# A change to a kernel

A Trainium2 kernel in raw Bass. Each change is traced through the code before it is run; then its result is given, and at the end why.

## The inputs

From the reference program:

~~~python
kernel_name = 'mk_adj_preln_d2_adj_256_422be1'
~~~

The reference program's inputs, by name, type and shape:

~~~text
x: float32 [64, 256, 256]
adj: float32 [64, 256, 256]
L0_gnn_W: float32 [256, 256]
L0_gnn_b: float32 [256]
L1_gnn_w_se: float32 [3, 256]
L1_gnn_b_se: float32 [3]
L1_gnn_conv1_w: float32 [256, 256, 1]
L1_gnn_bn1_g: float32 [256]
L1_gnn_bn1_b: float32 [256]
L1_gnn_bn1_m: float32 [256]
L1_gnn_bn1_v: float32 [256]
L1_gnn_conv2_w: float32 [256, 256, 17]
L1_gnn_bn2_g: float32 [256]
L1_gnn_bn2_b: float32 [256]
L1_gnn_bn2_m: float32 [256]
L1_gnn_bn2_v: float32 [256]
L1_gnn_w_msg: float32 [256, 256]
L1_gnn_b_msg: float32 [256]
L1_gnn_w_ih: float32 [768, 512]
L1_gnn_b_ih: float32 [768]
L1_gnn_w_hh: float32 [768, 256]
L1_gnn_b_hh: float32 [768]
~~~

## The kernel

This version passes the check below. Parts that the changes do not touch are left out, as marked.

~~~python
import math
from contextlib import ExitStack
import numpy as np
import concourse.bass as bass
from concourse import mybir
F32 = mybir.dt.float32
F32R = mybir.dt.float32r
ACT = mybir.ActivationFunctionType
ALU = mybir.AluOpType
AX_X = mybir.AxisListType.X
NT = 80
NF = NT // 2
TILE = 64
EPS = 1e-5
TINY = 1e-30
def bins():
    return [(0, False), (NF, False)] + [(f, im) for f in range(1, NF) for im in (False, True)]
def spectrum_rows(s, inverse=False):
    out = []
    for f, im in bins():
        v = -np.sin(2 * np.pi * f * s / NT) if im else np.cos(2 * np.pi * f * s / NT)
        out.append(v * ((1.0 if f in (0, NF) else 2.0) / NT) if inverse else v)
# ... lines 23 to 29 left out
GT_COLUMNS = sum(end - first for first, end in REACHED)
def idft_table():
# ... lines 32 to 34 left out
    out = np.concatenate([g[64 * q:64 * q + 64, first + 8:end + 8] for q, (first, end) in enumerate(REACHED)], axis=1)
    return np.concatenate([out, out]).astype(np.float32)
def tap_table():
    k = np.arange(17) - 8
    out = np.zeros((7, 17, 4, 20, 7))
    for r, (f, im) in enumerate(bins()):
        re, imag = np.cos(2 * np.pi * k * f / NT), np.sin(2 * np.pi * k * f / NT)
        v = re if f in (0, NF) else imag - re if im else -imag - re
        for o in range(7):
            out[o, :, r // 20, r % 20, o] = v
    of = np.repeat(np.eye(7), 17, axis=0)
    return np.ascontiguousarray(np.concatenate([out.reshape(119, 560), of], axis=1).astype(np.float32))
class Place:
    def __init__(self, nc, at):
        self.nc, self.at = nc, at
    def __call__(self, name, shape, dt=F32):
        t = self.nc.alloc_sbuf_tensor_at(name, shape, dt, offset=self.at)
        self.at += -(-4 * math.prod(shape[1:]) // 32) * 32
        return t
    def hl(self, name, shape):
        return [self(f"{name}{h}", shape, F32R) for h in "hl"]
class Engine:
    def __init__(self, e):
        self.e, self.past = e, {}
    def wait_ge(self, sem, v):
        if v > self.past.get(sem.name, 0):
            self.past[sem.name] = v
            self.e.wait_ge(sem, v)
def mm3(lhs, rhs, o, first, last, pairs):
    n = 3 * len(pairs)
    i = 0
    for l, r in pairs:
        for a, c in ((0, 0), (0, 1), (1, 0)):
            yield lhs[a][l], rhs[c][r], o, first and i == 0, last and i == n - 1
            i += 1
def multiply(e, steps):
    for l, r, o, start, stop in steps:
# ... lines 72 to 83 stand in the diff
def gnn_kernel(nc, x, adj, adjt, w0t, w1mt, wset, wgt, w2r, bc, cols, ftab, gtab, ttab, eye, out):
    NB = x.shape[0]
    NP, NG = NB // 2, NB // 4
    NW = -(-256 // 7)
    UNITS = 2 * -(-NW // 3)
    x_v = x.rearrange("b (t p) c -> b p t c", p=128)
    adj_v = adj.rearrange("b (t p) m -> b p t m", p=128)
    adjt_v = adjt.rearrange("b (t p) m -> b p t m", p=128)
    blocked = "(p n) (j i) (h q k) -> p h q i n j k"
    out_v = out.rearrange(blocked, n=2, i=32, h=2, k=32)
    x2_d = nc.dram_tensor("x2_d", (NB, 256, 256), F32, kind="Internal").ap()
    xh_d = nc.dram_tensor("xh_d", (128, 2, NF // 2, NG, 64), F32, kind="Internal").ap()
    xn_d = nc.dram_tensor("xn_d", (NP, 128, 2, 2, 256), F32, kind="Internal").ap()
    x2_v = x2_d.rearrange(blocked, n=2, i=32, h=2, k=32)
    y_d = nc.dram_tensor("y_d", (NB, 4 * NT, 256), F32, kind="Internal").ap()
    nm_d = nc.dram_tensor("nm_d", (NB, 128, 512), F32, kind="Internal").ap()
    with ExitStack() as ctx:
        S = {n: ctx.enter_context(nc.semaphore(n)) for n in NAMES}
        P = [ctx.enter_context(nc.psum_tensor(f"P{i}", [128, 512], F32)) for i in range(8)]
        keep = Place(nc, -(-nc.sbuf_base // 64) * 64)
# ... lines 104 to 106 left out
        gt = keep("gt", [128, GT_COLUMNS])
# ... lines 108 to 110 left out
        third = Place(nc, keep.at)
        taps = keep("taps", [119, NW, 256])
        wg = third.hl("wg", [128, 6, 768])
        third = Place(nc, keep.at)
# ... lines 115 to 119 left out
        p1, p2, p3 = Place(nc, keep.at), Place(nc, keep.at), Place(nc, keep.at)
        ft = p1("ft", [128, 2 * NT])
# ... lines 122 to 128 left out
        half = p1("half", [128, 4])
        guard = p1("guard", [128, 4])
        s2t = p1("s2t", [119, NW])
# ... lines 132 to 136 left out
        p1.at = spectra_at = keep.at + 40960
# ... lines 138 to 140 left out
        at = [p1(f"at{i}", [128, 512]) for i in range(7)]
        x2 = [p1(f"x2{i}", [128, 2, 256]) for i in range(2)]
        uvf = p1("uvf", [128, 2, 256])
        stage = Place(nc, p1.at)
# ... lines 145 to 147 left out
        ones = stage("ones", [128, 128])
        diag = stage("diag", [128, 6, 128])
        s1r = stage("s1r", [128, 256])
        s2r = stage("s2r", [128, 7 * NW])
        s2m = stage("s2m", [119, NW, 7])
        ms = p1.hl("ms", [128, 2, 256])
        ax = p1.hl("ax", [128, 512])
        nm = p1("nm", [128, 512])
        uvh = p1("uvh", [128, 2, 256], F32R)
        uv = p1("uv", [128, 2, 256], F32R)
        tcm = p1("tcm", [128, 2, 512])
        h1 = [p1(f"h1{i}", [128, 2, 256]) for i in range(2)]
        af = p1("af", [128, 512])
        xst = [p1(f"xst{i}", [128, 2, NT, 16]) for i in range(2)]
        wf.append(p2("wf1", [128, 20, 2, 256]))
        assert p2.at == spectra_at
# ... lines 164 to 171 stand in the diff
        yt = [p3(f"yt{i}", [128, 5, 128]) for i in range(4)]
        nmx = [p3.hl(f"nmx{i}", [128, 2, 512]) for i in range(2)]
        xct = [p3(f"xct{i}", [128, 2, 256]) for i in range(2)]
        xcx = [p3.hl(f"xcx{i}", [128, 2, 2, 256]) for i in range(2)]
        oo = [p3(f"oo{i}", [128, 2, 2, 256]) for i in range(2)]
        tr = p3("tr", [128, 512])
        tz = p3("tz", [128, 512])
        gn = p3("gn", [128, 512])
        nn = p3("nn", [128, 512])
        ot = p3("ot", [128, 2, 256])
        x2l = [p3(f"x2l{i}", [128, 2, 2, 256]) for i in range(2)]
        DFT, OUT0, NMP, DIST, AG, SXN, CM1, CM0 = range(8)
        TURNS = NB + 11
        def loaded(b, ring):
            return 16 * (b // ring + 1)
# ... lines 187 to 197 left out
        def load_adjt(e, b):
            e.wait_ge(S["ah"], b - 1)
            e.wait_ge(S["am"], b - 6)
            e.e.dma_start(at[b % 7][:, :].rearrange("p (t m) -> p t m", t=2), adjt_v[b]).then_inc(
                S[f"lat{b % 2}"], 16)
        def store_spectra(e, k):
            g, c, r = k // 4, k % 2, k % 4 // 2
            e.wait_ge(S[f"xe{c}"], 4 * g + 4)
            e.e.dma_start(xh_d[:, c, r * NF // 4:(r + 1) * NF // 4, g, :],
                          xst[g % 2][:, c, r * NF:(r + 1) * NF, :].rearrange("p (q s) t -> p q (s t)", s=4)).then_inc(
# ... lines 208 to 237 left out
        def spectrum_out(e, b, c):
# ... lines 239 to 242 left out
            for half in "ab":
                e.wait_ge(S[f"sx{half}{g % 2}"], 32 * (g // 2))
            e.e.copy(dst, src).then_inc(S[f"xe{c}"], 1)
# ... lines 246 to 250 left out
        def first_scalar(e, i):
            if live(i, 5):
# ... lines 253 to 257 left out
                e.e.copy(xx[0][:, :], xt[:, :]).then_inc(S["xxhi"], 1)
# ... lines 259 to 272 left out
                    t = e.e.activation(xn[:, n, :], x2[b % 2][:, n, :], ACT.Relu,
                                       bias=m[:, 38 + n:39 + n], scale=m[:, 36 + n:37 + n])
                t.then_inc(S["xn"], 1)
            if live(i, 2):
                b = i - 2
                e.wait_ge(S["agg"], b + 1)
                e.wait_ge(S["out0"], b)
                e.e.copy(ag[0][:, :], P[AG][:, :]).then_inc(S["aghi"], 1)
            if live(i, 6):
                b = i - 6
                e.wait_ge(S["dist"], b + 1)
                e.wait_ge(S["axlo"], b)
                e.e.activation(af[:, :], P[DIST][:, :], ACT.Exp, scale=2.0).then_inc(S["af"], 1)
            if live(i, 5):
                b = i - 5
# ... lines 288 to 294 stand in the diff
                e.e.activation(uvf[64:96, 0, :], P[SXN][64:96, 0:256], ACT.Square,
                               bias=bse[64:96, :]).then_inc(S["uvf"], 1)
            if live(i, 7):
                spectrum_out(e, i - 7, 0)
            if live(i, 6):
                b = i - 6
                e.wait_ge(S["am"], b + 1)
                e.wait_ge(S["nmp"], b)
                e.e.copy(ax[0][:, :], af[:, :]).then_inc(S["axhi"], 1)
            if live(i, 7):
                spectrum_out(e, i - 7, 1)
            if i < NB + 2 and live(i, 6):
                relu(e, i - 6)
            if live(i, 7):
                b = i - 7
                e.wait_ge(S["nmp"], b + 1)
                e.wait_ge(S["snm"], 16 * b)
                e.e.copy(nm[:, :], P[NMP][:, :]).then_inc(S["nm"], 1)
# ... lines 313 to 321 left out
            if live(i, 4):
# ... lines 323 to 326 left out
                e.e.copy(xt[:, :], P[SXN][:, :]).then_inc(S["xt"], 1)
# ... lines 328 to 333 left out
        def agg_low(e, b):
            e.wait_ge(S["aghi"], b + 1)
            e.wait_ge(S["out0"], b)
            e.e.tensor_tensor(ag[1][:, :], P[AG][:, :], ag[0][:, :], ALU.subtract).then_inc(S["aglo"], 1)
        def first_vector(e, i):
            if live(i, 6):
# ... lines 340 to 344 left out
                e.wait_ge(S["bm_in"], 16)
# ... lines 346 to 348 left out
            if live(i, 5):
# ... lines 350 to 354 left out
                e.e.tensor_tensor(xx[1][:, :], P[SXN][:, :], xx[0][:, :], ALU.subtract).then_inc(S["xxlo"], 1)
# ... lines 356 to 368 left out
            if live(i, 1):
# ... lines 370 to 372 left out
                e.wait_ge(S["eye2_in"], 16)
                e.e.tensor_tensor(ah[b % 2][:, :], at[b % 7][:, :], eye2[:, :], ALU.add).then_inc(S["ah"], 1)
            if i == 2:
                agg_low(e, 0)
                e.wait_ge(S["chi"], 1)
                e.e.tensor_tensor(w0[1][:, :, :], st_w0[:, :, :], w0[0][:, :, :], ALU.subtract).then_inc(S["clo"], 1)
            if live(i, 3):
# ... lines 380 to 385 left out
                e.wait_ge(S["b0_in"], 16)
# ... lines 387 to 419 left out
            if live(i, 6):
# ... lines 421 to 423 left out
                e.e.scalar_tensor_tensor(out=ms[1][:, :, :], in0=tcm[:, :, 256:512], scalar=0.0, in1=ms[0][:, :, :],
                                         op0=ALU.max, op1=ALU.subtract).then_inc(S["mslo"], 1)
# ... lines 426 to 447 left out
        def moments(e, m, base, done):
            mv = m[:, base + 12:base + 16].rearrange("p (t s) -> p s t", t=2)
            e.e.tensor_tensor(m[:, base + 16:base + 18], guard[:, 0:2], mv[:, 0, :], ALU.subtract)
            e.e.tensor_tensor(m[:, base + 18:base + 20], guard[:, 2:4], mv[:, 1, :], ALU.add).then_inc(done, 1)
        def first_gpsimd(e, i):
            if live(i, 4):
# ... lines 454 to 458 left out
                e.e.tensor_tensor(m[:, 36:38], m[:, 58:60], half[:, 0:2], ALU.pow).then_inc(S["rs1"], 1)
                e.wait_ge(S["rs1"], b + 1)
                e.e.tensor_tensor(m[:, 38:40], m[:, 56:58], m[:, 36:38], ALU.mult).then_inc(S["n1b"], 1)
            if live(i, 1):
# ... lines 463 to 468 left out
                e.e.tensor_tensor(m[:, 26:30], m[:, 18:22], half[:, 0:4], ALU.pow).then_inc(S["rs0"], 1)
# ... lines 470 to 475 left out
            if live(i, 10, NW):
                j = i - 10
                e.wait_ge(S[f"tap{j % 2}"], loaded(j, 2))
                e.wait_ge(S["s2t"], 2)
                n = 17 * parts(j)
                e.e.tensor_scalar(taps[0:n, j, :], taps[0:n, j, :], s2t[0:n, j:j + 1], None,
                                  ALU.mult).then_inc(S["taps"], 1)
            if live(i, 6):
# ... lines 484 to 486 left out
                e.e.tensor_tensor(af[:, :], af[:, :], at[b % 7][:, :], ALU.mult).then_inc(S["am"], 1)
                e.wait_ge(S["axhi"], b + 1)
                e.wait_ge(S["nmp"], b)
                e.e.tensor_tensor(ax[1][:, :], af[:, :], ax[0][:, :], ALU.subtract).then_inc(S["axlo"], 1)
        def first_tensor(e, i):
            if live(i, 3):
# ... lines 493 to 498 left out
                for n in range(2):
                    t = multiply(e.e, mm3([{f: h[:, f * 256 + n * 128:f * 256 + n * 128 + 128] for f in range(2)}
# ... lines 501 to 504 left out
            if live(i, 7):
# ... lines 506 to 511 left out
                for d in range(2):
                    t = multiply(e.e, mm3([{m: h[:, m, d * 128:d * 128 + 128] for m in range(2)} for h in ms],
# ... lines 514 to 518 left out
            if live(i, 2):
# ... lines 520 to 523 left out
                for f in range(2):
                    for m in range(2):
                        t = e.e.matmul(P[AG][:, f * 256:f * 256 + 256], hd[b % 2][:, m, f * 128:f * 128 + 128],
                                       ah[b % 2][:, m * 256:m * 256 + 256], start=m == 0, stop=m == 1,
                                       skip_group_check=True)
                t.then_inc(S["agg"], 1)
            if live(i, 6):
                b = i - 6
                e.wait_ge(S["uv"], b + 1)
                e.wait_ge(S["af"], b)
                for m in range(2):
                    t = e.e.matmul(P[DIST][:, m * 256:m * 256 + 256], uv[0:96, 0, m * 128:m * 128 + 128],
                                   uv[0:96, 1, :], start=True, stop=True, skip_group_check=True)
                t.then_inc(S["dist"], 1)
            if live(i, 5):
                b = i - 5
                e.wait_ge(S["xxhi"], b + 1)
                e.wait_ge(S["xxlo"], b + 1)
                e.wait_ge(S["clo"], 3)
                multiply(e.e, mm3([{c: h[:, c, :] for c in range(2)} for h in wse],
                                  [{c: h[:, c * 256:c * 256 + 256] for c in range(2)} for h in xx],
                                  P[SXN][:, 0:256], True, True, [(0, 0), (1, 1)])).then_inc(S["s"], 1)
# ... lines 546 to 552 stand in the diff
                    e.wait_ge(S[f"xe{c}"], b)
                    for n in range(2):
                        t = e.e.matmul(P[k][:, n * 2 * NT:n * 2 * NT + 2 * NT], h1[b % 2][:, n, c * 128:c * 128 + 128],
                                       ft[:, :], start=True, stop=True, skip_group_check=True)
                    t.then_inc(S[f"dft{c}"], 1)
            if live(i, 5):
                b = i - 5
                for k, n, name, freed in ((CM1, 1, "cm1", "tcm1"), (CM0, 0, "cm0", "tcm0")):
                    e.wait_ge(S[freed], b)
                    multiply(e.e, mm3([{c: h[:, c * 256 + n * 128:c * 256 + n * 128 + 128] for c in range(2)}
                                       for h in xx],
                                      [{c: h[:, c, :] for c in range(2)} for h in w1m],
                                      P[k][:, :], True, True, [(0, 0), (1, 1)])).then_inc(S[name], 1)
            if live(i, 4):
                b = i - 4
                e.wait_ge(S["xn"], b + 1)
                e.wait_ge(S["ident_in"], 16)
# ... lines 570 to 587 left out
        def units_out(e, n):
            e.wait_ge(S["wevd"], min(n, EARLY))
            e.wait_ge(S["wev"], n - EARLY)
        def filter_unit(e, n):
            part = n // UNITS
            c, j0, turns = unit_parts(n)
            k = unit_bank(n)
            e.wait_ge(S["taps"], NW)
            e.wait_ge(S["tt_in"], 16)
            if n < ONE_BANK:
                e.wait_ge(S["aglo"], NB)
                e.wait_ge(S["wevd"], n)
            else:
                for name in ("aglo", "uvf", "xxlo", "tcm0", "tcm1"):
                    e.wait_ge(S[name], NB)
                units_out(e, max(n - 3, ONE_BANK))
            for m in range(turns):
                n_rows = 17 * parts(j0 + m)
                t = e.e.matmul(P[k][:, m * 140:m * 140 + 140], taps[0:n_rows, j0 + m, c * 128:c * 128 + 128],
                               tt_w[0:n_rows, part * 140:part * 140 + 140],
                               start=True, stop=True, skip_group_check=True)
            t.then_inc(S["unit"], 1)
        def unit_out(e, n):
# ... lines 611 to 617 stand in the diff
                src = P[unit_bank(n)][:, 0:140 * turns].rearrange("p (m r o) -> p m r o", m=turns, r=20)
            else:
                dst = wf[part % 2][:, :, c, 7 * j0:256]
                src = P[unit_bank(n)][:, 0:140].rearrange("p (r o) -> p r o", r=20)[:, :, 0:parts(j0)]
            if n < EARLY:
                e.e.tensor_copy(dst, src).then_inc(S["wevd"], 1)
            else:
                e.e.copy(dst, src).then_inc(S["wev"], 1)
        AHEAD = 4
        def units_in(f, chunk):
            part, m = f // 10, 2 * (f % 10) + chunk
            if part == 3 or m >= 18:
                return range(0)
            first = AHEAD if part == 0 else 0
            n = UNITS - first
            first += UNITS * (part + 1)
            return range(first + n * m // 18, first + n * (m + 1) // 18)
        def load_groups(e, q, first, end):
            for c in range(2):
                e.e.dma_start(xl[q % 2][:, 16 * c + first:16 * c + end, :],
                              xh_d[:, c, q, first:end, :]).then_inc(
# ... lines 639 to 645 left out
                load_groups(e, q, 0, NG - 1)
        def load_last_spectra(e):
            e.wait_ge(S["sxa1"], 32 * (NG // 2))
            for q in range(2):
                load_groups(e, q, NG - 1, NG)
        def load_spectra(e, q):
            for name in ("sxa0", "sxa1", "sxb0", "sxb1"):
                e.wait_ge(S[name], 32 * (NG // 2))
            e.wait_ge(S["xhi"], 2 * q - 2)
            e.wait_ge(S["xlo"], 2 * q - 2)
            load_groups(e, q, 0, NG)
        def spectra_loaded(e, f):
            e.wait_ge(S[f"lxh{f // 2 % 2}"], 32 * (f // 4 + 2))
        def bin_of(f):
            return xl[f // 2 % 2][:, :, 32 * (f % 2):32 * (f % 2) + 32].rearrange("p g (q t) -> p q g t", q=2)
        def by_group(t):
# ... lines 662 to 671 stand in the diff
            e.e.copy(by_group(xh[f % 3][0]), bin_of(f)).then_inc(S["xhi"], 1)
        def spectra_lo(e, f):
            h, l = xh[f % 3]
            e.wait_ge(S["xhi"], f + 1)
            e.wait_ge(S["frq"], 2 * f - 4)
            e.e.tensor_tensor(by_group(l), bin_of(f), by_group(h), ALU.subtract).then_inc(S["xlo"], 1)
        def weights_of(f):
            return wf[f // 10 % 2][:, 2 * (f % 10):2 * (f % 10) + 2, :, :]
        IN_PSUM = 31
        def first_part(f):
            return P[6 + f % 2][:, :].rearrange("p (c o) -> p c o", c=2)
# ... lines 683 to 693 stand in the diff
            if f >= IN_PSUM:
                if f >= IN_PSUM + 2:
                    e.wait_ge(S["wsum"], f - 2)
# ... lines 697 to 716 stand in the diff
                return
            e.wait_ge(S["wpart"], f + 1 - IN_PSUM)
            e.e.tensor_tensor(l[:, 0, :, :], first_part(f), h[:, 0, :, :], ALU.subtract)
            e.e.tensor_tensor(l[:, 1, :, :], weights_of(f)[:, 1, :, :], h[:, 1, :, :], ALU.subtract).then_inc(S["wlo"], 1)
        def main(chunk):
            return P[chunk]
        def common(chunk):
            return P[2 + chunk]
        def freq(e, f, chunk):
            n = 2 * f + chunk
            xb, wb = xh[f % 3], wh[f % 3]
            def product(o, q, k):
                return multiply(e.e, mm3([{c: x[:, q, c, 128 * chunk:128 * chunk + 128] for c in range(2)} for x in xb],
# ... lines 730 to 745 stand in the diff
            product(main(chunk)[:, 256:512], 0 if f else 1, 1).then_inc(S["frq"], 1)
        def common_out(e, f, chunk):
            n = 2 * f + chunk
            e.wait_ge(S["com"], n - 1)
            e.wait_ge(S["ye"], n - 1)
            e.e.mul(mt[chunk][:, :], common(chunk)[:, 0:256], 0.5).then_inc(S["mt"], 1)
        def freq_out(e, f, chunk):
            n = 2 * f + chunk
            e.wait_ge(S["frq"], n + 1)
            e.wait_ge(S[f"sy{n % 4}"], 16 * (n // 4))
            if f == 0:
                e.e.tensor_copy(yo[n % 4][:, :], main(chunk)[:, :]).then_inc(S["ye"], 1)
                return
            e.wait_ge(S["mt"], n - 1)
            e.e.tensor_tensor(yo[n % 4][:, :].rearrange("p (q o) -> p q o", q=2),
                              main(chunk)[:, :].rearrange("p (q o) -> p q o", q=2),
                              mt[chunk][:, :].unsqueeze(1).broadcast_to((128, 2, 256)),
                              ALU.add).then_inc(S["ye"], 1)
        def freq_store(e, f, chunk):
            n = 2 * f + chunk
            e.wait_ge(S["ye"], n + 1)
# ... lines 767 to 773 stand in the diff
            e.wait_ge(S["frq"], 2 * NF)
            e.wait_ge(S["idf"], b - 3)
            for n in (b // 32, b // 32 + 2):
                e.wait_ge(S[f"sy{n}"], 16 * (2 * NF // 4))
            for o in range(2):
# ... lines 779 to 790 stand in the diff
            e.e.dma_start(nms[b % 2][:, :, :].rearrange("p c t -> p (c t)"), nm_d[b]).then_inc(S[f"lnm{b % 2}"], 16)
        def out_tile(p, o, q):
            return x2l[p % 2][32 * q:32 * q + 32, o, :, :].rearrange("p n (j k) -> p n j k", k=32)
        def load_x2(e, p):
            e.wait_ge(S["frq"], 2 * NF)
            e.wait_ge(S[f"so{p % 2}"], 128 * (p // 2))
            for o in range(2):
                for q in range(4):
                    e.e.dma_start(out_tile(p, o, q), x2_v[p, o, q]).then_inc(S[f"lx2{p % 2}"], 16)
        def store_out_half(e, i, quarters):
            e.wait_ge(S["osb"], 2 * NP + i)
            for q in quarters:
                e.e.dma_start(out_v[NP - 1, 1, q][:, i], out_tile(NP - 1, 1, q)[:, i]).then_inc(
                    S[f"so{(NP - 1) % 2}"], 16)
        def store_out(e, p, o, quarters):
# ... lines 806 to 809 left out
        def split_wg_hi(e, k):
            c = WG[k]
            e.wait_ge(S[f"lwg{c}"], 16)
            e.wait_ge(S["unit"], 4 * UNITS)
            e.e.copy(wg[0][:, c, :], raw_wg[c][:, :]).then_inc(S["wghi"], 1)
        def split_wg_lo(e, k):
            c = WG[k]
            e.wait_ge(S["wghi"], k + 1)
            e.wait_ge(S["unit"], 4 * UNITS)
            e.e.tensor_tensor(wg[1][:, c, :], raw_wg[c][:, :], wg[0][:, c, :], ALU.subtract).then_inc(S["wg"], 1)
        def split_nm_hi(e, b):
# ... lines 821 to 823 left out
            e.e.copy(nmx[p % 2][0][:, :, n * 256:n * 256 + 256], nms[b % 2][:, :, :]).then_inc(S["nmhi"], 1)
        def split_nm_lo(e, b, done):
# ... lines 826 to 829 left out
            e.e.tensor_tensor(o[1], nms[b % 2][:, :, :], o[0], ALU.subtract).then_inc(done, 1)
        def split_xn_hi(e, p):
            e.wait_ge(S[f"lxn{p % 2}"], loaded(p, 2))
            e.wait_ge(S["gz"], 2 * (p - 1))
            e.e.copy(xnx[p % 2][0][:, :, :],
                     xnf[p % 2][:, :, :, :].rearrange("p c i t -> p c (i t)")).then_inc(S["xnhi"], 1)
        def split_xn_lo(e, p, done):
            o = xnx[p % 2]
            e.wait_ge(S["xnhi"], p + 1)
            e.wait_ge(S["gz"], 2 * (p - 1))
            e.e.tensor_tensor(o[1][:, :, :], xnf[p % 2][:, :, :, :].rearrange("p c i t -> p c (i t)"),
                              o[0][:, :, :], ALU.subtract).then_inc(done, 1)
        def idft_bank(b, o):
            return 4 + 2 * (b % 2) + o
        def idft_columns(b):
# ... lines 845 to 851 stand in the diff
            g = 0
            for q, (first, end) in enumerate(REACHED):
                for o in range(2):
                    rows = slice(64 * o, 64 * o + 64)
                    t = e.e.matmul(P[idft_bank(b, o)][:, at + first:at + end], y[rows, q, :], gt[rows, g:g + end - first],
                                   start=q == 0, stop=q == 4, skip_group_check=True)
                g += end - first
            t.then_inc(S["idf"], 1)
        def branch_sum(e, b):
            p, n = b // 2, b % 2
            t = xct[b % 2]
            e.wait_ge(S["idf"], (b // 4 + 1) * 4)
            at = idft_columns(b)
            e.wait_ge(S[f"lxn{p % 2}"], loaded(p, 2))
            e.wait_ge(S["xclo"], b - 1)
            e.wait_ge(S["xchi"], b - 1)
            for c in range(2):
                d = e.e.scalar_tensor_tensor(out=t[:, c, :], in0=P[idft_bank(b, c)][:, at:at + 256],
# ... lines 870 to 872 left out
        def branch_lo(e, b):
# ... lines 874 to 877 left out
            e.e.scalar_tensor_tensor(out=o[1][:, :, n, :], in0=t[:, :, :], scalar=0.0, in1=o[0][:, :, n, :],
                                     op0=ALU.max, op1=ALU.subtract).then_inc(S["xclo"], 1)
# ... lines 880 to 889 left out
        def gate(e, p, o, k, n, blocks, first, last, at=0, end=512):
            xc = [h[:, :, :, :].rearrange("p c i t -> p c (i t)") for h in xcx[p % 2]]
            mov = [{**{c: xc[h][:, c, at:end] for c in range(2)},
                    **{2 + c: nmx[p % 2][h][:, c, at:end] for c in range(2)},
                    **{4 + c: xnx[p % 2][h][:, c, at:end] for c in range(2)}} for h in range(2)]
            w = [{c: h[:, c, n * 256 + o * 128:n * 256 + o * 128 + 128] for c in range(6)} for h in wg]
            return multiply(e.e, mm3(w, mov, P[k][:, 0:end - at], first, last, [(c, c) for c in blocks]))
        def gates_tensor(e, p, o, middle):
# ... lines 898 to 902 left out
            e.wait_ge(S["ye"], 2 * NF - 1)
# ... lines 904 to 906 left out
            e.wait_ge(S["ye"], 2 * NF)
# ... lines 908 to 962 left out
        def gates_vector(e, p, o, late):
# ... lines 964 to 973 left out
            e.e.tensor_tensor(tr[:, :], xnf[p % 2][:, o, :, :].rearrange("p i t -> p (i t)"), nn[:, :],
                              ALU.subtract).then_inc(S["dl"], 1)
# ... lines 976 to 993 left out
        def last_vector(e):
            p, n = NP - 1, 2 * NP - 1
            for i in range(2):
                at, end = 256 * i, 256 * i + 256
# ... lines 998 to 1000 left out
                e.e.scalar_tensor_tensor(out=tz[:, at:end], in0=tz[:, at:end], scalar=1.0, in1=tr[:, at:end],
                                         op0=ALU.add, op1=ALU.mult).then_inc(S["e"], 1)
                e.wait_ge(S["e"], n + 1 + i)
                e.e.scalar_tensor_tensor(out=o, in0=tz[:, at:end], scalar=0.5, in1=nn[:, at:end],
# ... lines 1005 to 1028 left out
        def _(sync):
# ... lines 1030 to 1032 left out
            sync.dma_start(col[:, 0:31], cols).then_inc(S["col_in"], 16)
            load_adjt(e, 0)
            sync.dma_start(eye2[:, :], eye).then_inc(S["eye2_in"], 16)
            load_x(e, 1)
            load_adj(e, 1)
            load_adjt(e, 1)
            sync.dma_start(st_w0[:, :, :], w0t.rearrange("(k p) n -> p k n", p=128)).then_inc(S["w0_in"], 16)
            load_x(e, 2)
            load_adj(e, 2)
            sync.dma_start(ident[:, :], eye[:, 0:128]).then_inc(S["ident_in"], 16)
            sync.dma_start(b0[:, :], bc[:, 0, :]).then_inc(S["b0_in"], 16)
            first_sync(e, 2)
            sync.dma_start(st_w1[:, :, :], w1mt.rearrange("(k p) n -> p k n", p=128)).then_inc(S["w1_in"], 16)
            sync.dma_start(st_se[:, :, :], wset.rearrange("(k p) n -> p k n", p=128)).then_inc(S["se_in"], 16)
            sync.dma_start(b1m[:, 256:512], bc[:, 1, :]).then_inc(S["bm_in"], 16)
            first_sync(e, 3)
# ... lines 1049 to 1059 stand in the diff
                    load_last_spectra(e)
            first_stage_done(e)
            for f in range(NF):
                if f % 2 and (f + 3) // 2 < NF // 2:
                    load_spectra(e, (f + 3) // 2)
                for k in WG_LOADS.get(f, ()):
                    load_wg(e, WG[k])
                if f == 36:
                    load_pair(e, 0)
                if f > 37:
                    load_nm(e, f - 38)
                for chunk in range(2):
                    freq_store(e, f, chunk)
            for b in range(4):
                load_y(e, b)
            for p in range(2):
# ... lines 1076 to 1095 left out
        def _(scalar):
# ... lines 1097 to 1099 left out
            e.wait_ge(S["w0_in"], 16)
            scalar.copy(w0[0][:, :, :], st_w0[:, :, :]).then_inc(S["chi"], 1)
            first_scalar(e, 2)
            e.wait_ge(S["ident_in"], 16)
# ... lines 1104 to 1109 left out
            scalar.copy(s1r[:, :], P[CM1][:, 0:256])
            scalar.copy(b1m[:, 0:256], P[CM1][:, 256:512]).then_inc(S["normrow"], 1)
            e.wait_ge(S["w1s"], 1)
            scalar.copy(w1m[0][:, :, :], st_w1[:, :, :]).then_inc(S["chi"], 1)
            e.wait_ge(S["se_in"], 16)
            scalar.copy(wse[0][:, :, :], st_se[:, :, :]).then_inc(S["chi"], 1)
            e.wait_ge(S["rows"], 2)
            scalar.copy(s2r[:, 0:256], P[CM0][:, 0:256])
            scalar.copy(s2r[:, 256:7 * NW], P[CM0][:, 0:7 * NW - 256]).then_inc(S["normrow"], 1)
            first_scalar(e, 4)
            e.wait_ge(S["clo"], 3)
            e.wait_ge(S["s2t"], 2)
            for i in range(5, TURNS):
                first_scalar(e, i)
            for n in range(EARLY, UNITS):
                if n == UNITS - 6:
                    first_stage_done(e)
                    spectra_hi(e, 0)
                unit_out(e, n)
            for f in range(2):
                weights_hi(e, f)
            for n in range(UNITS, UNITS + 2):
                unit_out(e, n)
            spectra_hi(e, 1)
# ... lines 1134 to 1142 stand in the diff
                    unit_out(e, n)
                if f:
                    common_out(e, f, 1)
                for n in units_in(f, 1):
                    unit_out(e, n)
                if f + 2 < NF:
                    weights_hi(e, f + 2)
                if f in WG_HIGHS:
                    split_wg_hi(e, WG_HIGHS[f])
                if f == 38:
                    split_xn_hi(e, 0)
            e.wait_ge(S["frq"], 2 * NF)
            for n in range(2):
                split_nm_hi(e, n)
            for k in range(4, 6):
                split_wg_hi(e, k)
# ... lines 1159 to 1171 left out
        def _(vector):
            e = Engine(vector)
            first_vector(e, 0)
            e.wait_ge(S["col_in"], 16)
            vector.tensor_scalar(cold[:, 20:24], col[:, 12:16], EPS, None, ALU.add).then_inc(S["consts"], 1)
# ... lines 1177 to 1182 left out
            vector.tensor_tensor(cold[:, 4:8], col[:, 4:8], cold[:, 4:8], ALU.subtract).then_inc(S["consts"], 1)
# ... lines 1184 to 1190 left out
            e.wait_ge(S["w1_in"], 16)
# ... lines 1192 to 1196 left out
            vector.tensor_tensor(w1m[1][:, :, :], st_w1[:, :, :], w1m[0][:, :, :], ALU.subtract).then_inc(S["clo"], 1)
            e.wait_ge(S["chi"], 3)
            vector.tensor_tensor(wse[1][:, :, :], st_se[:, :, :], wse[0][:, :, :], ALU.subtract).then_inc(S["clo"], 1)
            e.wait_ge(S["normrow"], 2)
            e.wait_ge(S["tt_in"], 16)
            vector.tensor_tensor(s2m[:, :, :], s2r[0:119, :].rearrange("p (j o) -> p j o", o=7),
                                 tt_w[:, 560:567].unsqueeze(1).broadcast_to((119, NW, 7)), ALU.mult).then_inc(S["s2t"], 1)
            e.wait_ge(S["s2t"], 1)
            vector.tensor_reduce(s2t[:, :], s2m[:, :, :], AX_X, ALU.add).then_inc(S["s2t"], 1)
            e.wait_ge(S["clo"], 3)
            e.wait_ge(S["s2t"], 2)
            for i in range(5, TURNS):
                first_vector(e, i)
            first_stage_done(e)
            weights_lo(e, 0)
# ... lines 1212 to 1219 stand in the diff
                if f + 2 < NF:
                    weights_sum(e, f + 2)
                    weights_lo(e, f + 2)
                if f == NF - 2:
                    for k in range(2):
                        split_wg_lo(e, k)
            e.wait_ge(S["frq"], 2 * NF)
            for n in range(2):
                split_nm_lo(e, n, S["nmlov"])
            for k in range(2, 6):
                split_wg_lo(e, k)
            for b in range(2):
                branch_sum(e, b)
            for b in range(2):
                branch_lo(e, b)
            for p in range(NP):
                b, more = 2 * p, p + 1 < NP
                gates_vector(e, p, 0, lambda: None)
                if more:
                    branch_vector(e, b + 2)
                if p:
                    out_vector(e, p - 1, 1)
                out_vector(e, p, 0)
                gates_vector(e, p, 1, lambda: branch_vector(e, b + 3) if more else None)
            last_vector(e)
        @block.gpsimd
        def _(gpsimd):
# ... lines 1247 to 1260 stand in the diff
            for i in range(2, 5):
                first_gpsimd(e, i)
            e.wait_ge(S["clo"], 3)
            e.wait_ge(S["s2t"], 2)
            for i in range(5, TURNS):
                first_gpsimd(e, i)
            first_stage_done(e)
            for f in range(NF):
                if f:
                    spectra_sum(e, f)
                if f == 1:
                    e.wait_ge(S["wlo"], 2)
                spectra_lo(e, f)
            e.wait_ge(S["xlo"], NF)
            e.wait_ge(S["frq"], 2 * NF)
            for p in range(NP - 1):
                split_xn_lo(e, p + 1, S["xnlop"])
                split_nm_lo(e, 2 * p + 2, S["nmlop"])
                split_nm_lo(e, 2 * p + 3, S["nmlop"])
# ... lines 1280 to 1286 stand in the diff
                first_tensor(e, i)
            e.wait_ge(S["diag"], 1)
            for n in range(4):
                t = tensor.matmul(P[CM1][:, n * 128:n * 128 + 128], ones[:, :], diag[:, n, :],
                                  start=True, stop=True, skip_group_check=True)
            t.then_inc(S["rows"], 1)
            for n in range(2):
                t = tensor.matmul(P[CM0][:, n * 128:n * 128 + 128], ones[:, :], diag[:, 4 + n, :],
                                  start=True, stop=True, skip_group_check=True)
            t.then_inc(S["rows"], 1)
            first_tensor(e, 4)
            e.wait_ge(S["normrow"], 2)
            for i in range(5, TURNS):
                first_tensor(e, i)
            for n in range(EARLY, UNITS + AHEAD):
# ... lines 1302 to 1304 left out
            for f in range(NF):
                for chunk in range(2):
                    freq(e, f, chunk)
                    for n in units_in(f, chunk):
# ... lines 1309 to 1317 left out
def kernel(**inputs):
# ... lines 1319 to 1324 left out
    for base, halves in ((0, ((0, 0), (0, -1), (-1, 0))), (32, ((0, 0), (0, -1))), (64, ((0, 0), (-1, 0)))):
        for k, half in enumerate(halves):
# ... lines 1327 to 1329 left out
            bse[rows_k, 1:3] = half
    by_part = lambda v: v.reshape(-1, 128).T
    arrays = {
# ... lines 1333 to 1345 left out
        "ftab": dft_table(),
        "gtab": idft_table(),
# ... lines 1348 to 1358 left out
~~~

## The check

Each version is built for the chip and then run in the instruction-level simulator with its race detector on. The run must end, and the outputs must be finite and agree with the reference within bounds. A version can fail by a data race, a semaphore race, a deadlock, NaN or inf, wrong values, a read of memory that it has not written, or a refusal by the build. The simulator fills memory that was never written with NaN and refuses most reads of bytes that still belong to an earlier tile.

## Change 1, to the kernel above

~~~diff
--- before.py
+++ after.py
@@ -72,12 +72,12 @@
         done = e.matmul(o, l, r, start=start, stop=stop, skip_group_check=True)
     return done
 NAMES = """
-half one ident_in col_in eye2_in w0_in b0_in tt_in w1_in se_in bm_in ft_in gt_in tap0 tap1 s2t
+ident_in col_in eye2_in w0_in b0_in tt_in w1_in se_in bm_in ft_gt_in tap0 tap1 s2t
 consts crs diag rows normrow w1s chi clo ones taps
 ldx0 ldx1 lda0 lda1 lat0 lat1 st0 ag0a ag0 deg0 degm rs0 dd sd sbias hd ah agg aghi aglo
 out0 u x2 sx20 sx21 st1 ag1a ag1 rs1 n1b xn xnt xt sxt xxhi xxlo s uvf uvh uv cm0 cm1 tcm0 tcm1 h1 mshi mslo
 dist af am axhi axlo nmp nm snm dft0 dft1 xe0 xe1 sxa0 sxa1 sxb0 sxb1
-unit wev wevd lxh0 lxh1 xsum xhi xlo wsum wpart whi0 whi wlo frq com mt ye sy0 sy1 sy2 sy3
+unit wev wevd lxh0 lxh1 xsum xhi xlo wsum wpart whi wlo frq com mt xshi xslo wshi wslo ye sy0 sy1 sy2 sy3
 lwg0 lwg1 lwg2 lwg3 lwg4 lwg5 wghi wg ly0 ly1 ly2 ly3 lxn0 lxn1 lnm0 lnm1 nmhi nmlov nmlop xnhi xnlov xnlop
 idf xct xchi xclo ghn gr gin gz gn tr v w nn tz dl e oo lx20 lx21 ot osb so0 so1
 """.split()
@@ -164,8 +164,13 @@
         xl = [p2(f"xl{i}", [128, 32, 64]) for i in range(2)]
         xh = [p2.hl(f"xh{i}", [128, 2, 2, 256]) for i in range(3)]
         wh = [p2.hl(f"wh{i}", [128, 2, 2, 256]) for i in range(3)]
-        xsum = [p2(f"xsum{i}", [128, 2, 256]) for i in range(3)]
-        wsum = [p2(f"wsum{i}", [128, 2, 256]) for i in range(3)]
+        xsh = [p2(f"xsh{i}", [128, 2, 256], F32R) for i in range(2)]
+        wsh = [p2(f"wsh{i}", [128, 2, 256], F32R) for i in range(2)]
+        lows = Place(nc, p2.at)
+        xsum = [p2(f"xsum{i}", [128, 2, 256]) for i in range(2)]
+        wsum = [p2(f"wsum{i}", [128, 2, 256]) for i in range(2)]
+        xsl = [lows(f"xsl{i}", [128, 2, 256], F32R) for i in range(2)]
+        wsl = [lows(f"wsl{i}", [128, 2, 256], F32R) for i in range(2)]
         mt = [p2(f"mt{i}", [128, 256]) for i in range(2)]
         yo = [p2(f"yo{i}", [128, 512]) for i in range(4)]
         xnx.append(p3.hl("xnx1", [128, 2, 512]))
@@ -288,7 +293,7 @@
                 e.wait_ge(S["s"], b + 1)
                 e.wait_ge(S["uv"], b)
                 e.wait_ge(S["col_in"], 16)
-                e.wait_ge(S["ones"], 2)
+                e.wait_ge(S["ones"], 4)
                 e.e.activation(uvf[0:32, :, :], P[SXN][0:32, 0:256].unsqueeze(1).broadcast_to((32, 2, 256)),
                                ACT.Identity, bias=bse[0:32, :])
                 e.e.activation(uvf[32:64, 1, :], P[SXN][32:64, 0:256], ACT.Square, bias=bse[32:64, :])
@@ -546,7 +551,7 @@
             if live(i, 7):
                 b = i - 7
                 e.wait_ge(S["h1"], b + 1)
-                e.wait_ge(S["ft_in"], 16)
+                e.wait_ge(S["ft_gt_in"], 16)
                 for c, k in ((0, DFT), (1, OUT0)):
                     if c == 1:
                         e.wait_ge(S["u"], min(b + 5, NB))
@@ -611,7 +616,8 @@
             part = n // UNITS
             c, j0, turns = unit_parts(n)
             e.wait_ge(S["unit"], n + 1)
-            e.wait_ge(S["whi"], 10 * (part - 1))
+            if part > 1:
+                e.wait_ge(S["whi"], 10 * (part - 1) + 1)
             e.wait_ge(S["wlo"], 10 * (part - 1))
             if parts(j0) == 7:
                 dst = wf[part % 2][:, :, c, 7 * j0:7 * (j0 + turns)].rearrange("p r (m o) -> p m r o", m=turns)
@@ -662,10 +668,18 @@
             return t[:, :, :, :].rearrange("p q c (g t) -> p q (c g) t", g=16)
         def spectra_sum(e, f):
             spectra_loaded(e, f)
-            e.wait_ge(S["frq"], 2 * f - 4)
+            e.wait_ge(S["com"], 2 * f - 4)
             x = bin_of(f)
-            e.e.tensor_tensor(xsum[f % 3][:, :, :].rearrange("p c (g t) -> p (c g) t", g=16), x[:, 0], x[:, 1],
+            e.e.tensor_tensor(xsum[f % 2][:, :, :].rearrange("p c (g t) -> p (c g) t", g=16), x[:, 0], x[:, 1],
                               ALU.add).then_inc(S["xsum"], 1)
+        def spectra_sum_hi(e, f):
+            e.wait_ge(S["xsum"], f)
+            e.wait_ge(S["com"], 2 * f - 4)
+            e.e.copy(xsh[f % 2][:, :, :], xsum[f % 2][:, :, :]).then_inc(S["xshi"], 1)
+        def spectra_sum_lo(e, f):
+            e.wait_ge(S["xshi"], f)
+            e.e.tensor_tensor(xsl[f % 2][:, :, :], xsum[f % 2][:, :, :], xsh[f % 2][:, :, :],
+                              ALU.subtract).then_inc(S["xslo"], 1)
         def spectra_hi(e, f):
             spectra_loaded(e, f)
             e.wait_ge(S["frq"], 2 * f - 4)
@@ -683,11 +697,19 @@
         def weights_sum(e, f):
             units_out(e, UNITS * (f // 10 + 1))
             e.wait_ge(S["wpart"], f + 1 - IN_PSUM)
-            e.wait_ge(S["frq"], 2 * f - 4)
+            e.wait_ge(S["com"], 2 * f - 4)
             w = weights_of(f)
             first = w[:, 0, :, :] if f < IN_PSUM else first_part(f)
-            e.e.scalar_tensor_tensor(out=wsum[f % 3][:, :, :], in0=first, scalar=-1.0, in1=w[:, 1, :, :],
+            e.e.scalar_tensor_tensor(out=wsum[f % 2][:, :, :], in0=first, scalar=-1.0, in1=w[:, 1, :, :],
                                      op0=ALU.mult, op1=ALU.subtract).then_inc(S["wsum"], 1)
+        def weights_sum_hi(e, f):
+            e.wait_ge(S["wsum"], f)
+            e.wait_ge(S["com"], 2 * f - 4)
+            e.e.copy(wsh[f % 2][:, :, :], wsum[f % 2][:, :, :]).then_inc(S["wshi"], 1)
+        def weights_sum_lo(e, f):
+            e.wait_ge(S["wshi"], f)
+            e.e.tensor_tensor(wsl[f % 2][:, :, :], wsum[f % 2][:, :, :], wsh[f % 2][:, :, :],
+                              ALU.subtract).then_inc(S["wslo"], 1)
         def weights_hi(e, f):
             units_out(e, UNITS * (f // 10 + 1))
             e.wait_ge(S["frq"], 2 * f - 4)
@@ -697,20 +719,20 @@
                     e.wait_ge(S["wlo"], f - 1)
                 e.e.copy(first_part(f), weights_of(f)[:, 0, :, :]).then_inc(S["wpart"], 1)
             if f == 0:
-                e.e.copy(wh[0][0][:, 0, :, :], weights_of(0)[:, 0, :, :]).then_inc(S["whi0"], 1)
+                e.e.copy(wh[0][0][:, 0, :, :], weights_of(0)[:, 0, :, :]).then_inc(S["whi"], 1)
                 e.e.copy(wh[0][0][:, 1, :, :], weights_of(0)[:, 1, :, :]).then_inc(S["whi"], 1)
                 return
             e.e.copy(wh[f % 3][0][:, :, :, :], weights_of(f)).then_inc(S["whi"], 1)
         def weights_lo(e, f):
             h, l = wh[f % 3]
             if f == 0:
-                e.wait_ge(S["whi0"], 1)
+                e.wait_ge(S["whi"], 1)
                 e.e.tensor_tensor(l[:, 0, :, :], weights_of(0)[:, 0, :, :], h[:, 0, :, :], ALU.subtract)
-                e.wait_ge(S["whi"], 1)
+                e.wait_ge(S["whi"], 2)
                 e.e.tensor_tensor(l[:, 1, :, :], weights_of(0)[:, 1, :, :], h[:, 1, :, :],
                                   ALU.subtract).then_inc(S["wlo"], 1)
                 return
-            e.wait_ge(S["whi"], f + 1)
+            e.wait_ge(S["whi"], f + 2)
             e.wait_ge(S["frq"], 2 * f - 4)
             if f < IN_PSUM:
                 e.e.tensor_tensor(l[:, :, :, :], weights_of(f), h[:, :, :, :], ALU.subtract).then_inc(S["wlo"], 1)
@@ -730,16 +752,16 @@
                                          [{c: w[:, k, c, :] for c in range(2)} for w in wb],
                                          o, True, True, [(0, 0), (1, 1)]))
             if f:
-                e.wait_ge(S["xsum"], f)
-                e.wait_ge(S["wsum"], f)
+                e.wait_ge(S["xslo"], f)
+                e.wait_ge(S["wslo"], f)
                 e.wait_ge(S["mt"], n - 3)
-                for c in range(2):
-                    t = e.e.matmul(common(chunk)[:, 0:256], xsum[f % 3][:, c, 128 * chunk:128 * chunk + 128],
-                                   wsum[f % 3][:, c, :], start=c == 0, stop=c == 1, skip_group_check=True)
-                t.then_inc(S["com"], 1)
+                multiply(e.e, mm3([{c: x[f % 2][:, c, 128 * chunk:128 * chunk + 128] for c in range(2)}
+                                   for x in (xsh, xsl)],
+                                  [{c: w[f % 2][:, c, :] for c in range(2)} for w in (wsh, wsl)],
+                                  common(chunk)[:, 0:256], True, True, [(0, 0), (1, 1)])).then_inc(S["com"], 1)
             e.wait_ge(S["xhi"], f + 1)
             e.wait_ge(S["xlo"], f + 1)
-            e.wait_ge(S["whi"], f + 1)
+            e.wait_ge(S["whi"], f + 2)
             e.wait_ge(S["wlo"], f + 1)
             e.wait_ge(S["ye"], n - 1)
             product(main(chunk)[:, 0:256], 1 if f else 0, 0)
@@ -767,7 +789,7 @@
             dst = y_d[32 * chunk:32 * chunk + 32].rearrange("b (j r) o -> (b j) r o", j=4)[:, 2 * f:2 * f + 2, :]
             e.e.dma_start(dst, yo[n % 4][:, :].rearrange("p (r o) -> p r o", r=2)).then_inc(S[f"sy{n % 4}"], 16)
         def load_wg(e, c):
-            e.wait_ge(S["whi"], 30)
+            e.wait_ge(S["whi"], 31)
             e.wait_ge(S["wlo"], 30)
             e.e.dma_start(raw_wg[c][:, :], wgt.rearrange("(k p) n -> k p n", p=128)[c]).then_inc(S[f"lwg{c}"], 16)
         def load_y(e, b):
@@ -779,12 +801,12 @@
                 e.e.dma_start(yt[b % 4][64 * o:64 * o + 64, :, :], y_d[b].rearrange("(q p) o -> p q o", p=64)[
                     :, :, 128 * o:128 * o + 128]).then_inc(S[f"ly{b % 4}"], 16)
         def load_pair(e, p):
-            e.wait_ge(S["whi"], 30)
+            e.wait_ge(S["whi"], 31)
             e.wait_ge(S["wlo"], 30)
             e.wait_ge(S["dl"], 2 * (p - 1))
             e.e.dma_start(xnf[p % 2][:, :, :, :], xn_d[p]).then_inc(S[f"lxn{p % 2}"], 16)
         def load_nm(e, b):
-            e.wait_ge(S["whi"], 30)
+            e.wait_ge(S["whi"], 31)
             e.wait_ge(S["wlo"], 30)
             e.wait_ge(S["nmlov"], min(b - 1, 2))
             e.wait_ge(S["nmlop"], b - 3)
@@ -845,7 +867,7 @@
             return 256 * (b // 2 % 2)
         def idft(e, b):
             e.wait_ge(S[f"ly{b % 4}"], 2 * loaded(b, 4))
-            e.wait_ge(S["gt_in"], 16)
+            e.wait_ge(S["ft_gt_in"], 32)
             e.wait_ge(S["xct"], b // 4 * 4)
             y = yt[b % 4]
             at = idft_columns(b)
@@ -1049,11 +1071,11 @@
             first_sync(e, 4)
             sync.dma_start(tt_w[:, :], ttab).then_inc(S["tt_in"], 16)
             first_sync(e, 5)
-            sync.dma_start(ft[:, :], ftab).then_inc(S["ft_in"], 16)
+            sync.dma_start(ft[:, :], ftab).then_inc(S["ft_gt_in"], 16)
             for i in range(6, TURNS):
                 first_sync(e, i)
                 if i == NB + 2:
-                    sync.dma_start(gt[:, :], gtab).then_inc(S["gt_in"], 16)
+                    sync.dma_start(gt[:, :], gtab).then_inc(S["ft_gt_in"], 16)
                 if i == NB + 4:
                     load_first_spectra(e)
                 if i == NB + 7:
@@ -1134,9 +1156,14 @@
             for n in range(UNITS + 2, UNITS + AHEAD):
                 unit_out(e, n)
             last_spectra_stored(e)
+            weights_sum_hi(e, 1)
             for f in range(NF):
                 if f:
                     common_out(e, f, 0)
+                if f and f + 1 < NF:
+                    weights_sum_hi(e, f + 1)
+                if f + 1 < NF:
+                    spectra_sum_hi(e, f + 1)
                 if f + 2 < NF:
                     spectra_hi(e, f + 2)
                 for n in units_in(f, 0):
@@ -1212,8 +1239,13 @@
             weights_lo(e, 1)
             last_spectra_stored(e)
             weights_sum(e, 1)
+            weights_sum_lo(e, 1)
             for f in range(NF):
                 freq_out(e, f, 0)
+                if f and f + 1 < NF:
+                    weights_sum_lo(e, f + 1)
+                if f + 1 < NF:
+                    spectra_sum_lo(e, f + 1)
                 if f == NF - 1:
                     split_xn_lo(e, 0, S["xnlov"])
                 freq_out(e, f, 1)
@@ -1247,14 +1279,13 @@
             e = Engine(gpsimd)
             gpsimd.memset(half[:, :], -0.5)
             gpsimd.memset(guard[:, 0:2], 0.0)
-            gpsimd.memset(guard[:, 2:4], EPS).then_inc(S["half"], 1)
-            gpsimd.memset(ones[:, :], 1.0).then_inc(S["one"], 1)
-            e.wait_ge(S["one"], 1)
+            gpsimd.memset(guard[:, 2:4], EPS).then_inc(S["ones"], 1)
+            gpsimd.memset(ones[:, :], 1.0).then_inc(S["ones"], 1)
+            e.wait_ge(S["ones"], 2)
             gpsimd.memset(uvf[32:64, 0, :], -0.5).then_inc(S["ones"], 1)
-            e.wait_ge(S["ones"], 1)
+            e.wait_ge(S["ones"], 3)
             gpsimd.memset(uvf[64:96, 1, :], -0.5).then_inc(S["ones"], 1)
-            e.wait_ge(S["half"], 1)
-            e.wait_ge(S["ones"], 2)
+            e.wait_ge(S["ones"], 4)
             first_gpsimd(e, 1)
             e.wait_ge(S["consts"], 1)
             gpsimd.tensor_tensor(cold[:, 0:4], cold[:, 20:24], half[:, 0:4], ALU.pow).then_inc(S["crs"], 1)
@@ -1280,7 +1311,7 @@
         @block.tensor
         def _(tensor):
             e = Engine(tensor)
-            e.wait_ge(S["one"], 1)
+            e.wait_ge(S["ones"], 2)
             for n in range(26):
                 tensor.matmul(P[CM1][:, 0:128], ones[:, :], ones[:, :], start=True, stop=True, skip_group_check=True)
             for i in range(4):
~~~

### Trace

1. Hunks in order.
- NAMES: drops half, one, whi0, ft_in, gt_in; adds ft_gt_in, xshi, xslo, wshi, wslo. The count stays equal.
- p2 layout: xsum/wsum go from rings of 3 to 2. New are xsh/wsh, and xsl/wsl placed by `lows` over xsum/wsum. mt and yo shift.
- uvf wait becomes `ones` 4; the ft wait moves to ft_gt_in.
- unit_out, load_wg, load_pair, load_nm, weights_lo, freq: whi thresholds rise by one.
- spectra_sum and weights_sum wait on com; four new split helpers.
- freq: the common product becomes mm3 of F32R halves into P[2]/P[3].
- idft waits ft_gt_in 32; the two table loads share it.
- Scalar and vector loops call the new helpers; the gpsimd prologue and the tensor wait use `ones`.

2. `ones`. The guard memset makes 1 and the ones memset makes 2. Each later uvf memset issues only after `wait_ge(S["ones"], 2)` and then 3. Can the tensor wait of 2 be met without the ones tile? No: only two increments exist before gpsimd itself passes 2. The scalar wait of 4 needs all four. Closed.

3. ft_gt_in. Can gt's partial DMA increments meet the wait of 16 for ft? The load of gt is issued at i = NB+2. NB is 64, since xl holds 2*NG = 32 groups. Stores of spectra wait `xe` 4g+4, and those copies follow dft, which follows the wait of 16. Reaching trip 66 should pass earlier store_spectra calls; the body of first_sync is left out. The wait of 32 needs both loads. No fault is visible.

4. whi. Bin 0 increments twice, bin f brings it to f+2. Lo of bin 0 waits 1, then 2; one scalar queue in strict FIFO makes both increments. For part 2, `10 * (part - 1) + 1` = 11 covers bin 9; part 3 gives 21, bin 19. For part 1 no wait is needed. load_wg's 31 covers bin 29. freq's f+2 is exact.

5. Is xsl over xsum safe? Gpsimd writes xsum[f%2] after com >= 2f-4. Common products start at f = 1, two each, so com = 2(f-2) means bin f-2 has been consumed. Scalar copies after `xsum` >= f. Vector writes xsl over the same bytes after `xshi` >= f, so the scalar read is complete. It is elementwise with identical address and shape, so each input is read at the position later written. Tensor waits `xslo` >= f. For f = 3 the next write needs com 2, meaning both chunks of bin 1. For f = 39 it needs com 74, bin 37. No reader remains.

6. The weights side. weights_sum (vector) writes wsum[f%2] after com 2f-4, scalar makes wsh after wsum >= f, and vector makes wsl after wshi >= f. The same-engine read of wsum is thus fenced through scalar. The PSUM copy for bins from 33 still waits `wsum` f-2. wf reuse waits wlo 10 or 20, which follows the matching weights_sum on vector. Closed.

7. Deadlock, first trips. Scalar weights_sum_hi(1) needs vector weights_sum(1), placed before vector's loop. At f=0 scalar waits xsum 1; gpsimd gives it after spectra_lo(0), which needs xhi 1, already made. Vector then passes xshi 1 and tensor bin 1 proceeds with xslo 1, wslo 1.
At f=1 scalar common_out needs com 1; weights_sum_hi(2) needs vector's end of trip 0; spectra_sum_hi(2) needs gpsimd trip 2, com 0. Vector trip 1 takes wshi 2, xshi 2, then freq_out(1,1) with mt 2 from scalar's later common_out, whose only needs are com 2 and ye 2.

8. Middle and last trips. At f=8 vector's weights_sum(10) waits for all units of part 1; scalar emits the last of them in trip 8, before its weights_sum_hi(10) in trip 9. The load of bins f+3, f+4 needs xhi and xlo f+1, while trip f needs only bin f+1 loaded for the sum. At f = 38 both sides make bin 39; at f = 39 `f + 1 < NF` stops both. wslo and xslo end at 39, as freq needs. No cycle.

9. Operands. The halves are F32R tiles written by copy and subtract, the scheme already used for xh and wh. Each matmul has K 128 and 256 columns, start on the first of six and stop on the last, in P[2] or P[3]. mt >= n-3 frees the bank: n=4 waits mt 1. The omitted low-low term leaves a tiny error. The sign and the 0.5 scale are unchanged.

10. Space. Per partition p2 now holds wf1 40960, xl 16384, xh 24576, wh 24576, sums 16384, mt 2048, yo 8192: 133120 bytes, formerly 129024. taps takes 37*1024 = 37888. wf0 at 40960 appears to sit before p2, because `assert p2.at == spectra_at` leaves room for wf1 only. These give 211968 before gt, tt_w and small tiles. The Trainium skill (SBUF) gives 224 KiB active, 229376 bytes, and about 208 KiB, 212992, once descriptor scratch is reserved. With tt_w at about 2272 the sum is over 212992 but well under 229376. Every printed DMA issues from sync or scalar, which need no SWDGE rings. The placements that would settle keep, and the builder's reserve, are left out. This stays a real risk.

11. Moved buffers against earlier readers. xsum[1] moves from p2 offset 108544 to 116736. Gpsimd writes it after first_stage_done and lxh0 64; load_last_spectra waits sxa1, not sxb1. Could the last b-half store still read xst there? Scalar's new write and vector's sums follow last_spectra_stored; gpsimd's does not. The start of xst depends on left-out p1 lines, so overlap cannot be shown. p3 tiles printed end near offset 81920 and do not reach yo.

12. Weighing. The counts, rings and queue order all close. The open risks are the space total first and the xst overlap second; neither follows from printed lines. The riskiest new access, xsl written over xsum, closes by `e.wait_ge(S["xshi"], f)` together with `e.wait_ge(S["com"], 2 * f - 4)`. The forecast is a pass with reserve.

Verdict before the run: it passes the check (chance of passing: 66 in 100).

### Result

The version failed with a data race.

~~~text
RaceCondition: Single-core race (core 0)
WRITE(xsum1_158) without proper synchronization with prior op READ(xst1_137) that updates sxb1 to 240, but this WRITE only waited on sxb1 >= 224. The prior op is SDMA packets on HWDGE queue of SP (qSPDynamicHW) engines 0,1,2,3,4,5,6,7,8,9,10,11,12,13,14,15 (#502 on engine 0).
Prior Instruction I-1209 :  SP DMACopy out=[dt.float32@xh_d_set+11200:[[40960, 128], [1024, 10], [1, 64]]] in=[dt.float32@xst1_137_set+640:[[2560, 128], [64, 10], [1, 64]]] queue=qSPDynamicHW mode=Copy oob_is_err=True cce_op=AluOpType.bypass single_packet=False ant_dge_precooked=True  update:S[sxb1]+=16
Current Instruction I-13953 :  PL TensorTensor wait:S[lxh0]>=64 out=[dt.float32@xsum1_158_set:[[512, 128], [1, 512]]] in=[dt.float32@xl0_139_set+32:[[2048, 128], [64, 32], [1, 16]], dt.float32@xl0_139_set+48:[[2048, 128], [64, 32], [1, 16]]] op=AluOpType.add  update:S[xsum]++1
~~~

## Trying a fix

Step 11 had the suspect: the moved `xsum[1]` overlaps `xst1`, whose b-half store raises sxb1 to 240, while gpsimd is ordered only behind 224. One repair is to make gpsimd wait for the full sxb1 count, 256, before its first sum. Scalar and vector already call `last_spectra_stored(e)`.

~~~diff
--- before.py
+++ after.py
@@ -1299,4 +1299,5 @@
             for f in range(NF):
                 if f:
+                    e.wait_ge(S["sxb1"], 32 * (NG // 2))
                     spectra_sum(e, f)
                 if f == 1:
~~~

The count 32 * (NG // 2) is the final one that `load_spectra` already waits for, and it covers both channel stores of the last group. The stores depend on nothing that gpsimd does in this loop, so no cycle arises. Both moved sum tiles are covered, and no bytes or increments are added. The remaining risk is a second fault that the first hid, in the new rings or in the shared `ft_gt_in` count; it is moderate. Chance of passing: 83 in 100.

The patched version passed the check.

The run confirms the overlap and the missing order; the patched version was not run on a chip. The patch cures the fault: 256 counts both channels' last b-half stores, and `xsum[0]`, written later on gpsimd, is covered too. The sums, the low halves queued behind them and the layout of the change stay; what is given up is any overlap of gpsimd's first sum with those stores. No other printed place needs mending.

## Why change 1 failed

A write over reused bytes must be ordered after the DMA read of their earlier owner, for instance by a wait for that DMA's semaphore or for something that itself comes after such a wait. `load_last_spectra` waits only for `sxa1`, the other half's semaphore. Before the change the address of `xsum[1]` kept it clear; putting `xsh` and `wsh` first took that away. Chip harm is possible and depends on timing: gpsimd's write is not on the store's ring, and no wait it passes orders it after the store's read.

The trace in hindsight. Step 11 had the suspect and did not follow it up: "The start of xst depends on left-out p1 lines, so overlap cannot be shown." Step 12 kept the overlap as an open risk but still wrote that "the counts, rings and queue order all close" and forecast a pass, although step 11 had noted that gpsimd's write does not follow `last_spectra_stored`. The printed code gave a strong hint. Before the change `wsum` filled 112640 to 118784, and its writer ran after `last_spectra_stored`, while gpsimd's `xsum[1]` ended at 110592 without that call. The new address lies inside the old guarded range.

Step 12 also ranked space above this overlap. The patched version adds no tile, so its total is the same, and it was built and passed; step 10's space risk was not a fault. Step 5 ordered the ring against bin f-2 only, which says nothing about the earlier stage's owner of those bytes.

To carry over. When a change inserts or reorders tiles in an address overlay, list which engine writes each moved tile first, and check that this write is ordered after the last use, DMA reads included, of the earlier stage's tile at the new address. A guard called on other engines covers it only if this engine then waits for something that they do after the guard.
